# A change to a kernel

A Trainium2 kernel in raw Bass. Each change is traced through the code before it is run; then its result is given, and at the end why.

## The kernel

This version passes the check below. Parts that the changes do not touch are left out, as marked.

~~~python
from contextlib import ExitStack
import concourse.bass as bass
from concourse import mybir
ALU = mybir.AluOpType
ACT = mybir.ActivationFunctionType
AXX = mybir.AxisListType.X
F32 = mybir.dt.float32
BF16 = mybir.dt.bfloat16
I32 = mybir.dt.int32
U32 = mybir.dt.uint32
P = 128
D = 128
B = 32
T = 64
NT = B * T // P
S = 1601
KF = S // P
SR = S - KF * P
NK = KF + 1
# ... lines 20 to 23 left out
def wait(eng, sem, count):
    if isinstance(count, int) and count <= 0:
        return
    eng.wait_ge(sem, count + CREDIT)
# ... lines 28 to 31 left out
class Kernel:
# ... lines 33 to 35 left out
    def sb(self, name, shape, dt=F32, ctx=None):
        return (ctx or self.ctx).enter_context(self.nc.sbuf_tensor("sb_" + name, shape, dt))
    def ps(self, name, shape, dt=F32, ctx=None):
        return (ctx or self.ctx).enter_context(self.nc.psum_tensor("ps_" + name, shape, dt))
    def sem(self, name):
        s = self.nc.alloc_semaphore(name=name)
        self.stage.append(s)
        return s
# ... lines 44 to 63 left out
    k.hn = k.sb("hn", [P, NT, D])
    k.hT = k.sb("hT", [P, NT * P])
# ... lines 66 to 68 left out
    k.ident = k.sb("ident", [P, P])
# ... lines 70 to 72 left out
    k.heads = k.sb("heads", [P, 16])
    k.subhead = k.sb("subhead", [P, 4])
# ... lines 75 to 77 left out
    k.quad = k.sb("quad", [P, 4])
# ... lines 79 to 148 left out
def norm_vector(k, v, s, src=None, dst=None, gain=None, shift=None):
# ... lines 150 to 166 left out
        v.tensor_tensor(dst[:, :, :], dst[:, :, :], shift[:, :].unsqueeze(1).to_broadcast([P, NT, D]), ALU.add).then_inc(s["norm"], NT)
# ... lines 168 to 170 left out
def norm_tensor(k, pe, s, banks, src=None):
# ... lines 172 to 180 left out
def norm_scalar(k, act, s, banks):
    for c in range(NT // 4):
        act.wait_ge(s["turned"], c + 1)
        act.activation(k.hT[:, 512 * c:512 * c + 512], banks[c % 2][:, :], ACT.Copy).then_inc(s["copied"], 1)
def stage_xattn0(k, s):
    nc, d = k.nc, k.dram
    H, DH, G = 16, 8, 4
    SCALE = DH ** -0.5
    HQ = H * T
# ... lines 190 to 194 left out
    PIECES = (0, 1, 2, 0, 1, 0)
    GROUPS = ((0, 1024), (1024, S))
    ctx = ExitStack()
    sb = lambda n, s, dt=F32: k.sb("a0_" + n, s, dt, ctx)
# ... lines 199 to 202 left out
    KD = [nc.dram_tensor(f"a0_KD{i}", (len(PIECES), P, S), BF16, kind="Internal").ap() for i in range(2)]
# ... lines 204 to 208 left out
    V = [sb(f"V{i}", [P, NK, D]) for i in range(2)]
    PTs = sb("PT", [P, 4, HQ])
    PT = [PTs[:, i, :] for i in range(4)]
    acc = sb("acc", [P, HQ])
    QT = k.hn[:, :, :].rearrange("p n d -> p (n d)")
# ... lines 214 to 228 left out
    M = k.ps("a0_M", [P, 512], F32, ctx)
# ... lines 230 to 253 left out
    with nc.Block() as block:
        @block.sync
        def _(sp):
# ... lines 257 to 277 left out
            def spread(lo, hi, sem):
                for r, part in enumerate((0, 0, 0, 1, 1, 2)):
                    sp.dma_start(QP[16 * r:16 * r + 16, :, lo:hi], QD[part][:, lo:hi].rearrange("(w i) s -> i w s", i=16)).then_inc(sem, 16)
# ... lines 281 to 330 left out
            def add(b, a, j):
                wait(pool, s["exp"], NK * b + j + 1)
                if j == 1:
                    wait(pool, s["sum"], b)
                    first = PT[slot(a, 0)]
                else:
                    wait(pool, s["acc"], (PTILE - 1) * b + j - 1)
                    first = acc
                pool.tensor_tensor(acc[:, :], first[:, :], PT[slot(a, j)][:, :], ALU.add).then_inc(s["acc"], 1)
# ... lines 340 to 365 left out
        def _(act):
            act.wait_ge(s["w"], 1)
            act.activation(k.w0Ta[:, :], PVf, ACT.Copy).then_inc(s["wc"], 1)
            def turned(b, a, c):
                c0, n = ccols(c)
                wait(act, s["tt"], 4 * b + c + 1)
                if c == 0:
                    wait(act, s["vp"], 4 * (b - 1))
                act.activation(CT[a][:, c0:c0 + n], bank(b, c)[:, 0:n], ACT.Copy).then_inc(s["ct"], 1)
# ... lines 375 to 384 left out
            def values(b, a, c):
# ... lines 386 to 394 left out
            def probs(b, a, j):
                g = NK * b + j
                n = wcols(j)
                wait(act, s["sc"], g + 1)
                wait(act, s["pv"], g - last_use(a, j) + 1)
                if added(b, a, j) is not None:
                    wait(act, s["acc"], added(b, a, j))
                act.activation(PT[slot(a, j)][0:n, :], SC[(a + j) % 2][0:n, :], ACT.Exp).then_inc(s["exp"], 1)
# ... lines 403 to 453 left out
        def _(v):
            v.tensor_scalar(bqs[:, :], k.bq[:, :], SCALE, None, ALU.mult).then_inc(s["wc"], 1)
# ... lines 456 to 471 left out
            def tops(b, u):
                wait(v, s["as"], NU * b + u + 1)
                if u < 24:
                    p, c = u % NP, u // NP
                    v.tensor_reduce(mx[:, p, c:c + 1], A[u % 2][:, :], AXX, ALU.max).then_inc(s["am"], 1)
                else:
                    h = 4 * (u - 24)
                    v.tensor_reduce(mx[:, h:h + 4, 3], A[u % 2][:, 0:4 * SR].rearrange("q (p s) -> q p s", s=SR), AXX, ALU.max)\
                     .then_inc(s["am"], 1)
            def top(b):
# ... lines 482 to 562 left out
        def _(pe):
# ... lines 564 to 566 left out
            def turn(b, a, c):
                bk = bank(b, c)
                early = isinstance(b, int) and b <= 2
                if c == 0:
                    pe.wait_ge(s[f"ld{a}"], 16 * (b - a) + 32)
                    wait(pe, s["v"], (0, 4, 7)[b] if early else 4 * b - 3)
                elif c == 3 and not early:
                    wait(pe, s["v"], 4 * b - 2)
                elif c >= depth(b):
                    wait(pe, s["ct"], 4 * b + c - depth(b) + 1)
                for j in range(4 * c, min(4 * c + 4, NK)):
                    src = C[a][:, j, :] if j < KF else CR[a][:, :]
                    m = wcols(j)
                    mm = pe.transpose(bk[:, P * (j % 4):P * (j % 4) + m], src, k.ident[0:m, 0:m])
                mm.then_inc(s["tt"], 1)
# ... lines 582 to 589 left out
            def values(b, a, c):
# ... lines 591 to 604 left out
            def tops(b, a, u):
# ... lines 606 to 619 left out
            def top(b):
# ... lines 621 to 625 left out
            def scores(b, a, j):
                g = NK * b + j
                m = wcols(j)
                if j == 0:
                    wait(pe, s["mx"], b + 1)
                wait(pe, s["exp"], g - 1)
                for p in range(NP):
                    mm = pe.matmul(SC[(a + j) % 2][0:m, P * p:P * p + P], KS[a][0:ROWS, p, P * j:P * j + m], QS[a][0:ROWS, p, :], start=True, stop=True)
                mm.then_inc(s["sc"], 1)
            def products(b, a, j):
                m = wcols(j)
                wait(pe, s["exp"], NK * b + j + 1)
                if j == 0:
                    wait(pe, s["pvc"], b)
                    wait(pe, s["v"], 8 if isinstance(b, int) and b == 0 else 4 * b + 4)
                for g in range(4):
                    mm = pe.matmul(PV[32 * g:32 * g + 32, 0, :], V[a][0:m, j, 32 * g:32 * g + 32],
                                   PT[slot(a, j)][0:m, G * T * g:G * T * g + G * T], start=(j == 0), stop=(j == NK - 1))
                if j >= PTILE:
                    for g in range(4):
                        mm = pe.matmul(PV[32 * g:32 * g + 32, 1, :], k.ones[0:m, 0:32],
                                       PT[slot(a, j)][0:m, G * T * g:G * T * g + G * T], start=False, stop=False, skip_group_check=True)
                mm.then_inc(s["pv"], 1)
# ... lines 649 to 731 left out
class Core:
    def __init__(self, k, tag, ctx, same_mask):
        self.k = k
        two = lambda n, sh: [k.sb(f"{tag}_{n}{a}", sh, F32, ctx) for a in range(2)]
# ... lines 736 to 757 left out
    def sums(self, pe, s, i):
        for a in range(2):
            wait(pe, s["lu"], 2 * i + a + 1)
            pe.matmul(self.T1[a][:, :, :], self.k.SL[:, :], self.E[a][:, :, :], start=True, stop=True).then_inc(s["cum"], 1)
# ... lines 762 to 797 left out
    def spread(self, v, s, i, ld):
        bc = lambda m: m[:, :].unsqueeze(1).to_broadcast([P, 4, P])
        for a in range(2):
            v.tensor_tensor(self.E[a][:, :, :], bc(self.k.U), ld[a].unsqueeze(2).to_broadcast([P, 4, P]), ALU.mult).then_inc(s["lu"], 1)
# ... lines 802 to 804 left out
        gs = [(a, 2 * i + a) for a in range(2)]
# ... lines 806 to 830 left out
        gs = [(a, 2 * i + a) for a in range(2)]
# ... lines 832 to 886 left out
def stage_delta0(k, s):
    nc, d = k.nc, k.dram
    ctx = ExitStack()
    sb = lambda n, s, dt=F32: k.sb("a1_" + n, s, dt, ctx)
    NG = NT // 4
    W = sb("W", [P, 2, D])
# ... lines 893 to 900 left out
    V = sb("V", [P, NT, D])
# ... lines 902 to 908 left out
    two = lambda n, sh: [sb(f"{n}{a}", sh) for a in range(2)]
# ... lines 910 to 912 left out
    flat = lambda t: t[:, :, :].rearrange("p a b -> p (a b)")
    Gp, Qp, T1, Wp = core.PP[0][:, 0], core.PP[0][:, 1], core.T1[0], core.W[0]
    PP, Sm = core.PP[1], flat(core.W[1])
# ... lines 916 to 974 left out
                v.tensor_copy(V[:, 2 * c:2 * c + 2, :], (PP[:, 0], PP[:, 1])[c % 2][:, 0:2, :]).then_inc(s["vc"], 1)
                v.tensor_copy(gb[:, :, 2 * c:2 * c + 2], (PP[:, 0], PP[:, 1])[c % 2][:, 2, 0:4].rearrange("p (j w) -> p w j", w=2)).then_inc(s["vc"], 1)
# ... lines 977 to 1070 left out
MOE_SEMS = ("up", "ge", "dn", "ax")
ROUTE_SEMS = ("lg", "r", "re")
# ... lines 1073 to 1110 left out
        mm = pe.matmul(logits[:, n, :], k.hT[:, P * n:P * n + P], w[:, :], start=True, stop=True)
# ... lines 1112 to 1114 left out
        sb = lambda n, sh, dt=F32: k.sb(f"{tag}_{n}", sh, dt, ctx)
        self.k, self.FB, self.up, self.down, self.func = k, FB, up, down, func
        self.H = [sb(f"H{i}", [P, FB, 512]) for i in range(2)]
# ... lines 1118 to 1173 left out
def stage_moe0(k, s):
    nc, d = k.nc, k.dram
    ctx = ExitStack()
    sb = lambda n, s, dt=F32: k.sb("a2_" + n, s, dt, ctx)
# ... lines 1178 to 1186 left out
    LG = k.ps("a2_L", [P, NT, E8], F32, ctx)
    banks = [m.Dn[i][:, :, :].rearrange("p j d -> p (j d)") for i in range(2)]
    with nc.Block() as block:
# ... lines 1190 to 1198 left out
        def turn(i):
            if i < E8:
                return [up[:, FB * i + f, :] for f in range(FB)], upT[:, FB * i:FB * i + FB, :]
            e = i - E8
            return [dn[:, e, P * f:P * f + P] for f in range(FB)], dnT[:, FB * e:FB * e + FB, :]
# ... lines 1204 to 1214 left out
                v.tensor_copy(turn(i)[1].rearrange("p f d -> p (f d)"), m.U[i % 4][:, :]).then_inc(s["wc"], 1)
# ... lines 1216 to 1244 left out
def stage_xattn1(k, s):
    nc, d = k.nc, k.dram
    H, DH = 8, 64
    HQ = H * T
# ... lines 1249 to 1255 left out
    sb = lambda n, s, dt=F32: k.sb("a3_" + n, s, dt, ctx)
# ... lines 1257 to 1261 left out
    QT = sb("QT", [P, B, H, T])
# ... lines 1263 to 1267 left out
    R = sb("R", [P, D])
# ... lines 1269 to 1286 left out
    M = k.ps("a3_M", [P, 512], F32, ctx)
# ... lines 1288 to 1294 left out
    PT = [sb(f"PT{i}", [P, 2 * HQ]) for i in range(4)]
# ... lines 1296 to 1305 left out
    with nc.Block() as block:
# ... lines 1307 to 1326 left out
        def _(pool):
# ... lines 1328 to 1347 left out
            def normalise(b, a):
                wait(pool, s["rc"], 4 * (b + 1))
                heads = lambda t: t[:, :].rearrange("p (h t) -> p h t", t=T)
                pool.tensor_tensor(on[:, :, T * a:T * a + T], heads(pvs), heads(rs), ALU.mult).then_inc(s["on"], 1)
            def sums(b, a, three):
# ... lines 1353 to 1394 left out
        def _(act):
# ... lines 1396 to 1409 left out
            def turned(b, a, c):
                c0, n = 512 * c, (512 if c < 3 else SR)
                bk = tbank(b, c)
                wait(act, s["tt"], 4 * b + c + 1)
                act.activation(XT[a][:, c0:c0 + n], bk[:, 0:n], ACT.Identity, bias=k.ident[:, 0:1], scale=keep[:, :]).then_inc(s["xt"], 1)
                act.activation(XTb[a][:, c0:c0 + n], bk[:, 0:n], ACT.Identity, bias=k.ident[:, 0:1], scale=keep[:, :]).then_inc(s["xb"], 1)
# ... lines 1416 to 1434 left out
            def probs(b, a, u):
                g = NB * b + u
                wait(act, s["sc"], g + 1)
                wait(act, s["pv"], g - 3)
                wait(act, s["acc"], added(b, u))
                m = rows(tiles(u)[0])
                n = HQ * len(tiles(u))
                act.activation(PT[u % 4][0:m, 0:n], SC[u % 2][0:m, 0:n], ACT.Exp).then_inc(s["exp"], 1)
# ... lines 1443 to 1482 left out
        def _(v):
# ... lines 1484 to 1492 left out
            v.tensor_scalar(k.rstd[:, :], k.mv[:, :, 1], LN_EPS, None, ALU.add).then_inc(s["n2"], 1)
# ... lines 1494 to 1501 left out
            v.tensor_tensor(k.hn[:, :, :], k.hn[:, :, :], blB[:, :].unsqueeze(1).to_broadcast([P, NT, D]), ALU.add).then_inc(s["n2"], 1)
# ... lines 1503 to 1516 left out
            def norm(b, a):
# ... lines 1518 to 1522 left out
            def tops(b, u):
                wait(v, s["as"], NU * b + u + 1)
                if u < 12:
                    v.tensor_reduce(mx[:, u % 4, u // 4:u // 4 + 1], A[u % 2][:, :], AXX, ALU.max).then_inc(s["am"], 1)
                else:
                    p0, n = (0, 3) if u == 12 else (3, 1)
                    w = SK - 3 * 512
                    v.tensor_reduce(mx[:, p0:p0 + n, 3], A[u % 2][:, 0:n * w].rearrange("q (p s) -> q p s", s=w), AXX, ALU.max)\
                     .then_inc(s["am"], 1)
            def top(b, a):
# ... lines 1533 to 1548 left out
            def add(pair):
                wait(v, s["y"], pair + 1)
                xs = k.x[:, bass.ds(pair, 1), :].rearrange("p o d -> p (o d)")
                v.tensor_tensor(xs, xs, M[:, 0:D], ALU.add).then_inc(s["x"], 1)
# ... lines 1553 to 1604 left out
        def _(pe):
# ... lines 1606 to 1634 left out
            def turn(b, a, c, pair=None):
                wait(pe, s["z"], NK * b + min(4 * c + 4, NK))
                if isinstance(b, int) and b < 2:
                    wait(pe, s["xb"], 4 * b + c - 1)
                elif c == 1 and not (isinstance(b, int) and b == 2):
                    wait(pe, s["rc"], 4 * (b - 2))
                elif c == 2 and pair is not None:
                    wait(pe, s["x"], pair)
                else:
                    wait(pe, s["xb"], 4 * b + c)
                for j in range(4 * c, min(4 * c + 4, NK)):
                    m = wcols(j)
                    mm = pe.transpose(tbank(b, c)[:, P * (j % 4):P * (j % 4) + m], C[a][0:m, j, :], k.ident[0:m, 0:m])
                mm.then_inc(s["tt"], 1)
# ... lines 1649 to 1651 left out
            def tops(b, a, u):
# ... lines 1653 to 1670 left out
            def top(b):
# ... lines 1672 to 1675 left out
            def scores(b, a, u):
# ... lines 1677 to 1691 left out
            def products(b, a, u):
                wait(pe, s["exp"], NB * b + u + 1)
                if u == 0:
                    if isinstance(b, int) and b == 0:
                        wait(pe, s["xb"], 8)
                    wait(pe, s["pvc"], b)
                    wait(pe, s["lat"], b + 1)
                    wait(pe, s["xn"], 2 * b + 2)
                for i, j in enumerate(tiles(u)):
                    m = rows(j)
                    mm = pe.matmul(PV[:, :], XN[a][0:m, j, :], PT[u % 4][0:m, HQ * i:HQ * i + HQ], start=(j == 0), stop=(j == NK))
                mm.then_inc(s["pv"], 1)
# ... lines 1704 to 1769 left out
def stage_delta1(k, s):
    nc, d = k.nc, k.dram
    H, DK, DV, KP_ = 4, 24, 48, 32
    KD, VD = H * DK, H * DV
# ... lines 1774 to 1776 left out
    sb = lambda n, sh, dt=F32: k.sb("a4_" + n, sh, dt, ctx)
    Win = sb("Win", [P, 2, P])
    cw = sb("cw", [P, 2, 4])
    cb = sb("cb", [P, 2])
# ... lines 1781 to 1793 left out
    n2 = sb("n2", [P, NT, 2 * H])
    t1, t2, t3, t4, ld, beta = (sb(n, [P, NT, H]) for n in ("t1", "t2", "t3", "t4", "ld", "beta"))
    two = lambda n, sh: [sb(f"{n}{a}", sh) for a in range(2)]
# ... lines 1797 to 1803 left out
    flat = lambda t: t[:, :, :].rearrange("p a b -> p (a b)")
    Gp, Qp, T1, Wb = core.PP[0][:, 0], core.PP[0][:, 1], core.T1[0], core.W[0]
    Sm = flat(core.W[1])
    QO, KO, VO, GO, AO = 0, KD, 2 * KD, 2 * KD + VD, 2 * KD + 2 * VD
    with nc.Block() as block:
# ... lines 1809 to 1832 left out
        def _(act):
# ... lines 1834 to 1836 left out
            act.activation(flat(Wc), Sm[0:VD // 2, 0:2 * D], ACT.Copy).then_inc(s["wfc"], 1)
            norm_scalar(k, act, s["n"], [flat(Gp), flat(Qp)])
            for g in range(8):
                i, c = g // 4, g % 4
                act.wait_ge(s["xz"], g + 1)
                act.activation(ZP[:, i, 8 * c:8 * c + 8, 1:T + 1], flat((T1, Wb)[g % 2]).rearrange("p (b t) -> p b t", t=T), ACT.Copy)\
                   .then_inc(s["xzc"], 1)
            for i in range(2):
                act.wait_ge(s[f"cv{i}"], 4)
                act.activation(XS[:, i, :], XS[:, i, :], ACT.Silu, bias=cb[:, i:i + 1]).then_inc(s[f"sl{i}"], 1)
# ... lines 1847 to 1849 left out
            act.activation(n2[:, :, :], n2[:, :, :], ACT.Sqrt).then_inc(s["l2s"], 1)
            act.wait_ge(s["g1"], 3)
            act.activation(t2[:, :, :], t1[:, :, :], ACT.Abs).then_inc(s["g2"], 1)
            act.wait_ge(s["g2"], 1)
            act.activation(t2[:, :, :], t2[:, :, :], ACT.Exp, scale=-1.0).then_inc(s["g2"], 1)
            act.activation(beta[:, :, :], beta[:, :, :], ACT.Exp, scale=-1.0).then_inc(s["g3"], 1)
            act.activation(alog[:, :], alog[:, :], ACT.Exp).then_inc(s["g3"], 1)
            act.wait_ge(s["l2"], 6)
            def front(i):
                for a in range(2):
                    g = 2 * i + a
                    wait(act, s["kt"], g - 1)
                    act.activation(kq[a][:, :, :], KP[:, bass.ds(g, 1), :, :, :].rearrange("p o w h c -> p (o w) (h c)"), ACT.Copy).then_inc(s["cp"], 1)
                for a in range(2):
# ... lines 1864 to 1866 left out
                    act.activation(kqT[a][:, :, :].rearrange("p w t -> p (w t)"), flat(core.W[a])[:, 0:2 * P], ACT.Copy).then_inc(s["ktc"], 1)
            def pair(i, more):
                for a in range(2):
                    g = 2 * i + a
                    wait(act, s["w4"], g - 1)
                    act.activation(vg[a][:, :, :], PR[:, bass.ds(g, 1), VO:VO + VD].rearrange("p o (h c) -> p (o h) c", c=DV), ACT.Copy)\
# ... lines 1873 to 1881 left out
            with act.Fori(0, NT // 2 - 1) as i:
                pair(i, True)
            pair(NT // 2 - 1, False)
            for n in range(NT):
# ... lines 1886 to 1888 left out
                act.activation(oT[n % 2][:, :, :], (T1, Wb)[n % 2][0:VD // 2, 0:2, :], ACT.Copy).then_inc(s["otc"], 1)
        @block.vector
        def _(v):
            norm_vector(k, v, s["n"])
            v.wait_ge(s["ldw"], 16 * 17)
# ... lines 1894 to 1905 left out
            for n in range(NT):
                v.wait_ge(s["pj"], n + 1)
                b0, b1 = ((flat(Gp), flat(Qp)), (flat(T1), flat(Wb)))[n % 2]
# ... lines 1909 to 1911 left out
            v.tensor_tensor(t1[:, :, :], PR[:, :, AO:AO + H], dtb[:, :].unsqueeze(1).to_broadcast([P, NT, H]), ALU.add).then_inc(s["g1"], 1)
            v.tensor_tensor(beta[:, :, :], PR[:, :, AO + H:W3], bb[:, :].unsqueeze(1).to_broadcast([P, NT, H]), ALU.add).then_inc(s["g1"], 1)
            v.wait_ge(s["g1"], 2)
            v.tensor_scalar(t3[:, :, :], t1[:, :, :], 0.0, None, ALU.max).then_inc(s["g1"], 1)
            v.tensor_tensor(SQ[:, :, 0:2 * KD], PR[:, :, 0:2 * KD], PR[:, :, 0:2 * KD], ALU.mult).then_inc(s["l2"], 1)
            v.wait_ge(s["l2"], 1)
            v.tensor_reduce(n2[:, :, :], SQ[:, :, 0:2 * KD].rearrange("p n (h c) -> p n h c", c=DK), AXX, ALU.add).then_inc(s["l2"], 1)
            v.wait_ge(s["l2"], 2)
            v.tensor_scalar(n2[:, :, :], n2[:, :, :], 1e-6, None, ALU.add).then_inc(s["l2"], 1)
            v.wait_ge(s["l2"], 3)
            v.reciprocal(n2[:, :, :], n2[:, :, :]).then_inc(s["l2"], 1)
            v.wait_ge(s["l2s"], 1)
            v.wait_ge(s["kz"], 1)
            for w, o in ((0, KO), (1, QO)):
                v.tensor_tensor(KP[:, :, w, :, 0:DK], PR[:, :, o:o + KD].rearrange("p n (h c) -> p n h c", c=DK),
                                n2[:, :, o // DK:o // DK + H].unsqueeze(3).to_broadcast([P, NT, H, DK]), ALU.mult).then_inc(s["l2"], 1)
# ... lines 1928 to 1930 left out
            v.reciprocal(beta[:, :, :], beta[:, :, :]).then_inc(s["g4"], 1)
            v.wait_ge(s["g2"], 2)
            v.wait_ge(s["g1"], 3)
            softplus_vector(v, s["sp"], t2[:, :, :], t1[:, :, :], t4[:, :, :], t3[:, :, :])
            v.scalar_tensor_tensor(out=ld[:, :, :], in0=t3[:, :, :], scalar=-1.0,
                                   in1=alog[:, :].unsqueeze(1).to_broadcast([P, NT, H]), op0=ALU.mult, op1=ALU.mult).then_inc(s["g4"], 1)
            v.wait_ge(s["g4"], 3)
            def front(i):
                for a in range(2):
                    wait(v, s["ktc"], 2 * i + a + 1)
                    wait(v, s["gq"], 2 * i + a - 1)
                    for w in range(2):
                        v.tensor_tensor(X4[a][:, w, :, :], kqT[a][:, w, :].unsqueeze(1).to_broadcast([P, H, P]),
                                        k.quad[:, :].unsqueeze(2).to_broadcast([P, H, P]), ALU.mult).then_inc(s["kx"], 1)
            def spread(i):
                for a in range(2):
                    v.tensor_copy(ldg[a][:, :], ld[:, bass.ds(2 * i + a, 1), :].rearrange("p o h -> p (o h)")).then_inc(s["ll"], 1)
                wait(v, s["ll"], 2 * i + 2)
                core.spread(v, s, i, [t[:, :] for t in ldg])
            def pair(i, more):
                gs = [(a, 2 * i + a) for a in range(2)]
                for a, g in gs:
                    v.tensor_copy(beg[a][:, :], beta[:, bass.ds(g, 1), :].rearrange("p o h -> p (o h)")).then_inc(s["lb"], 1)
# ... lines 1954 to 1959 left out
                if more:
                    spread(i + 1)
                for a, g in gs:
                    wait(v, s["w4"], g + 1)
                    v.tensor_tensor(ug[a][:, :, :], core.W[a][:, :, 0:DV], beg[a][:, :].unsqueeze(2).to_broadcast([P, H, DV]), ALU.mult).then_inc(s["u"], 1)
                for a, g in gs:
                    wait(v, s["oo"], g + 1)
                    v.tensor_copy(OA[:, bass.ds(g, 1), :].rearrange("p o (h c) -> p (o h) c", c=DV), core.W[a][:, :, 0:DV]).then_inc(s["oc"], 1)
            spread(0)
            front(0)
            with v.Fori(0, NT // 2 - 1) as i:
# ... lines 1971 to 1973 left out
            heads = lambda t: t.rearrange("p n (h c) -> p n h c", c=DV)
            O4, S4 = heads(OA[:, :, :]), heads(SQ[:, :, :])
            v.tensor_tensor(SQ[:, :, :], OA[:, :, :], OA[:, :, :], ALU.mult).then_inc(s["o1"], 1)
            v.wait_ge(s["o1"], 1)
            v.tensor_reduce(t1[:, :, :], S4, AXX, ALU.add).then_inc(s["o1"], 1)
            v.wait_ge(s["o1"], 2)
            v.tensor_scalar(t1[:, :, :], t1[:, :, :], 1.0 / DV, LN_EPS, ALU.mult, ALU.add).then_inc(s["o1"], 1)
            v.tensor_tensor(S4, heads(PR[:, :, GO:GO + VD]), gn[:, :].unsqueeze(1).unsqueeze(1).to_broadcast([P, NT, H, DV]), ALU.mult)\
# ... lines 1982 to 1986 left out
            v.tensor_tensor(O4, O4, t1[:, :, :].unsqueeze(3).to_broadcast([P, NT, H, DV]), ALU.mult).then_inc(s["o1"], 1)
# ... lines 1988 to 1992 left out
        def _(pe):
            pe.wait_ge(s["ldw"], 16 * 17)
            for i in range(2):
                mm = pe.transpose(Sm[:, 96 * i:96 * i + 96], Wso[:, i, :], k.ident[0:96, 0:96])
            mm.then_inc(s["wt"], 1)
            pe.wait_ge(s["wc"], 1)
            for i in range(2):
                mm = pe.matmul(Sm[0:96, D * i:D * i + D], WsoT[:, i, :], Wo[:, 0, :], start=True, stop=True)
            mm.then_inc(s["wf"], 1)
            norm_tensor(k, pe, s["n"], [flat(Gp), flat(Qp)])
            for g in range(8):
                i, c = g // 4, g % 4
                pe.wait_ge(s["n"]["copied"], c + 1)
                if g >= 2:
                    pe.wait_ge(s["xzc"], g - 1)
                pe.matmul(flat((T1, Wb)[g % 2]), Win[:, i, :], k.hT[:, 512 * c:512 * c + 512], start=True, stop=True).then_inc(s["xz"], 1)
            pe.wait_ge(s["sl0"], 1)
            pe.wait_ge(s["xzc"], 8)
            for n in range(NT):
                if n >= 2:
                    pe.wait_ge(s["pjc"], 2 * (n - 1))
                b0, b1 = ((flat(Gp), flat(Qp)), (flat(T1), flat(Wb)))[n % 2]
# ... lines 2015 to 2019 left out
            def front(i):
                for a in range(2):
# ... lines 2022 to 2024 left out
                    for w in range(2):
                        mm = pe.transpose(core.W[a][:, w, :], kq[a][:, w, :], k.ident[:, :])
                    mm.then_inc(s["kt"], 1)
            def pair(i, more):
                gs = [(a, 2 * i + a) for a in range(2)]
                for a, g in gs:
                    wait(pe, s["kx"], 4 * i + 2 * a + 2)
# ... lines 2032 to 2047 left out
                if more:
                    core.sums(pe, s, i + 1)
# ... lines 2050 to 2054 left out
            core.sums(pe, s, 0)
            front(0)
            with pe.Fori(0, NT // 2 - 1) as i:
                pair(i, True)
            pair(NT // 2 - 1, False)
            pe.wait_ge(s["o1"], 6)
            wait(pe, s["oc"], NT)
            def turned(n):
                if n >= 2:
                    pe.wait_ge(s["otc"], n - 1)
                for i in range(2):
                    mm = pe.transpose((T1, Wb)[n % 2][0:96, i, :], OA[:, n, 96 * i:96 * i + 96], k.ident[:, :])
                mm.then_inc(s["ot"], 1)
            turned(0)
            pe.wait_ge(s["sl1"], 1)
            for n in range(NT):
                if n + 1 < NT:
                    turned(n + 1)
                pe.wait_ge(s["otc"], n + 1)
                if n >= 2:
                    pe.wait_ge(s["x"], n - 1)
                y = (Gp, Qp)[n % 2][:, 0, :]
                for i in range(2):
                    pe.matmul(y, oT[n % 2][:, i, :], Wc[:, i, :], start=(i == 0), stop=False)
# ... lines 2079 to 2086 stand in the diff
    return s
def stage_ffn1(k, s):
    nc, d = k.nc, k.dram
    H, DH, KVH, Q4 = 16, 8, 4, P // B
    KD = KVH * DH
    ctx = ExitStack()
    sb = lambda n, sh, dt=F32: k.sb("a5_" + n, sh, dt, ctx)
    g1, b1, g2, b2 = (sb(n, [P, D]) for n in ("g1", "b1", "g2", "b2"))
    Wqr = sb("Wqr", [P, D])
    Wkvr = sb("Wkvr", [2 * KD, D])
    Wpr = sb("Wpr", [P, D])
    Wpp = sb("Wpp", [P, 4, KVH, DH])
    WqT, WpT, WkT = (sb(n, [P, P]) for n in ("WqT", "WpT", "WkT"))
    WkvT = sb("WkvT", [P, 2 * KD])
    Wrr = sb("Wrr", [E8, D])
    WrT = sb("WrT", [P, E8])
    W1 = sb("W1", [P, E8, 2 * P])
# ... lines 2104 to 2115 stand in the diff
    banks = [m.Dn[i][:, :, :].rearrange("p j d -> p (j d)") for i in range(2)]
    SB, OB = m.U[0:2], m.U[2:4]
    hb = lambda t: t[:, :].rearrange("p (h q) -> p h q", q=B)
    flat = lambda t: t[:, :, :].rearrange("p a b -> p (a b)")
    with nc.Block() as block:
# ... lines 2121 to 2130 stand in the diff
            sp.dma_start(Wkvr[:, :], d["L1_ffn_qkv_weight"][P:P + 2 * KD, :]).then_inc(s["ldw"], 16)
            sp.dma_start(Wpr[:, :], d["L1_ffn_proj_weight"]).then_inc(s["ldw"], 16)
# ... lines 2133 to 2138 stand in the diff
            for q in range(Q4):
                pool.wait_ge(s["cm"], q + 1)
                pool.affine_select(out=cmask[B * q:B * q + B, :], in_=cmask[B * q:B * q + B, :], compare_op=ALU.is_ge,
# ... lines 2142 to 2161 stand in the diff
            act.wait_ge(s["wt"], 1)
            act.activation(WqT[:, :], LG[:, 0:P], ACT.Copy).then_inc(s["wc"], 1)
            act.activation(WpT[:, :], LG[:, P:2 * P], ACT.Copy).then_inc(s["wc"], 1)
            act.activation(WkvT[:, :], LG[:, 2 * P:2 * P + 2 * KD], ACT.Copy).then_inc(s["wc"], 1)
            act.activation(WrT[:, :], LG[:, 3 * P:3 * P + E8], ACT.Copy).then_inc(s["wc"], 1)
            norm_scalar(k, act, s["n1"], banks)
            for c in range(NT // 4):
                act.wait_ge(s["q"], 2 * c + 1)
                act.activation(QT[:, 512 * c:512 * c + 512], SB[c % 2][:, :], ACT.Copy, scale=DH ** -0.5).then_inc(s["qc"], 1)
# ... lines 2171 to 2251 stand in the diff
        @block.tensor
        def _(pe):
            pe.wait_ge(s["ldw"], 16 * 10)
            pe.wait_ge(s["wk"], 1)
            pe.transpose(LG[:, 0:P], Wqr[:, :], k.ident[:, :])
            pe.transpose(LG[:, P:2 * P], Wpp[:, :, :, :].rearrange("p h k d -> p (h k d)"), k.ident[:, :])
            pe.transpose(LG[:, 2 * P:2 * P + 2 * KD], Wkvr[:, :], k.ident[0:2 * KD, 0:2 * KD])
            pe.transpose(LG[:, 3 * P:3 * P + E8], Wrr[:, :], k.ident[0:E8, 0:E8]).then_inc(s["wt"], 1)
            norm_tensor(k, pe, s["n1"], banks, Y)
            pe.wait_ge(s["wc"], 4)
            pe.wait_ge(s["wk"], 2)
            for c in range(NT // 4):
                pe.wait_ge(s["n1"]["copied"], c + 1)
                if c >= 2:
                    pe.wait_ge(s["qc"], 2 * (c - 1))
                h = k.hT[:, 512 * c:512 * c + 512]
# ... lines 2268 to 2302 stand in the diff
def store_sems(k):
    return {"stored": k.sem("stored")}
def stage_store(k, s):
    nc = k.nc
    with nc.Block() as block:
        @block.sync
        def _(sp):
            by_token = k.dram["out"].rearrange("b (n q) d -> q b n d", q=P // B)
            for q in range(P // B):
                sp.dma_start(by_token[q], k.x[B * q:B * q + B, :, :]).then_inc(s["stored"], 16)
            sp.wait_ge(s["stored"], 16 * (P // B))
def program(nc, dram):
    stages = [(setup_sems, stage_setup), (xattn0_sems, stage_xattn0), (delta0_sems, stage_delta0), (moe0_sems, stage_moe0),
              (xattn1_sems, stage_xattn1), (delta1_sems, stage_delta1), (ffn1_sems, stage_ffn1), (store_sems, stage_store)]
    with ExitStack() as ctx:
        k = Kernel(nc, ctx, dram)
        for sems, body in stages:
            k.run(sems, body)
INPUTS = [
    "x", "ctx_1024", "mask_BxS2_ik0",
    "L0_xattn_Wq", "L0_xattn_bq", "L0_xattn_Wk", "L0_xattn_bk", "L0_xattn_Wv", "L0_xattn_bv", "L0_xattn_Wo", "L0_xattn_bo",
# ... lines 2324 to 2332 left out
def kernel(**inputs):
# ... lines 2334 to 2338 left out
    for name in INPUTS:
        a = np.ascontiguousarray(inputs[name])
        arrays[f"in_{name}_dram"] = a
        dram[name] = nc.dram_tensor(f"in_{name}_dram", a.shape, mybir.dt.from_np(a.dtype), kind="ExternalInput").ap()
    dram["out"] = nc.dram_tensor("out_0_dram", (B, T, D), F32, kind="ExternalOutput").ap()
# ... lines 2344 to 2346 left out
~~~

## The check

Each version is built for the chip and then run in the instruction-level simulator with its race detector on. The run must end, and the outputs must be finite and agree with the reference within bounds. A version can fail by a data race, a semaphore race, a deadlock, NaN or inf, wrong values, a read of memory that it has not written, or a refusal by the build. The simulator fills memory that was never written with NaN and refuses most reads of bytes that still belong to an earlier tile.

## Change 1, to the kernel above

~~~diff
--- before.py
+++ after.py
@@ -2079,8 +2079,8 @@
                 pe.matmul(y, XS[:, 1, P * n:P * n + P], Wo[:, 1, :], start=False, stop=True).then_inc(s["y"], 1)
     ctx.close()
 def ffn1_sems(k):
-    s = {n: k.sem("a5_" + n) for n in ROUTE_SEMS + ("st", "ldx", "ldw", "cm", "wt", "wc", "wk", "q", "qc", "v", "vc", "h", "xh")}
-    for n in MOE_SEMS + ("kx", "qs", "vx", "sc", "dm", "dx", "ds", "ex", "su", "rc", "pn", "pt", "pv", "mo", "r1", "r2", "zt", "zc", "pr", "hx"):
+    s = {n: k.sem("a5_" + n) for n in ROUTE_SEMS + ("st", "sth", "ldx", "ldh", "ldw", "cm", "cb", "wt", "wc", "wk", "q", "qc", "v", "vc", "vz", "xh")}
+    for n in MOE_SEMS + ("kp", "ka", "sc", "dx", "ds", "ex", "su", "rc", "pt", "pv", "r2", "nr", "zt", "zc", "pr", "hx"):
         s[n] = k.counted("a5_" + n)
     for n in ("n", "n1", "n2"):
         s[n] = norm_sems(k, "a5" + n)
@@ -2104,12 +2104,18 @@
     W2 = sb("W2", [P, 2 * E8, D])
     cmask = sb("cmask", [P, B])
     Y = sb("Y", [P, NT, D])
+    HP = sb("HP", [P, NT, D])
+    HD = nc.dram_tensor("a5_HD", (B * T, D), F32, kind="Internal").ap()
+    KH = 10
     QT, KT = sb("QT", [P, NT * P]), sb("KT", [P, NT * P])
-    V = sb("V", [P, NT, KD])
+    tok = lambda q, g: q[:, :].rearrange("p (b t) -> p t b", t=T)[:, Q4 * g:Q4 * g + Q4, :]
+    cmb = sb("cmb", [B, H, B], BF16)
+    rep4 = sb("rep4", [B, Q4, B], BF16)
+    vx = sb("vx", [P, NT, Q4, KVH, KD])
+    kx = [sb(f"kx{i}", [P, Q4, H, B]) for i in range(4)]
     two = lambda n, sh: [sb(f"{n}{i}", sh) for i in range(2)]
-    qs, kx, vx = two("qs", [P, P]), two("kx", [P, Q4, H, B]), two("vx", [P, Q4, KD])
-    Sm, PT, Om = (two(n, [P, H, B]) for n in ("Sm", "PT", "Om"))
-    mm_, R, R2, zs = two("mm", [P, H]), two("R", [P, 4 * B]), two("R2", [P, 4 * B]), two("zs", [P, P])
+    Sm, PT = (two(n, [P, H, B]) for n in ("Sm", "PT"))
+    top, sum_, R, zs = two("top", [P, H]), two("sum", [P, H]), two("R", [P, P]), two("zs", [P, P])
     m = Moe(k, "a5m", ctx, 2, lambda e, f: W1[:, e, P * f:P * f + P], lambda e, f: W2[:, 2 * e + f, :], ACT.Gelu_apprx_tanh)
     LG = k.ps("a5_L", [P, 512], F32, ctx)
     logits = LG[:, 0:NT * E8].rearrange("p (n e) -> p n e", e=E8)
@@ -2121,10 +2127,6 @@
         @block.sync
         def _(sp):
             sp.dma_start(d["out"].rearrange("b t d -> (b t) d").rearrange("(n p) d -> p n d", p=P), k.x[:, :, :]).then_inc(s["st"], 16)
-            sp.wait_ge(s["st"], 16)
-            by_token = d["out"].rearrange("b (n q) d -> q b n d", q=Q4)
-            for q in range(Q4):
-                sp.dma_start(k.x[B * q:B * q + B, :, :], by_token[q]).then_inc(s["ldx"], 16)
             for t, n in ((g1, "ln1_weight"), (b1, "ln1_bias"), (g2, "ln2_weight"), (b2, "ln2_bias")):
                 sp.dma_start(t[:, :], d["L1_ffn_" + n].partition_broadcast(P)).then_inc(s["ldw"], 16)
             sp.dma_start(Wqr[:, :], d["L1_ffn_qkv_weight"][0:P, :]).then_inc(s["ldw"], 16)
@@ -2133,6 +2135,16 @@
             sp.dma_start(Wrr[:, :], d["L1_ffn_router_weight"]).then_inc(s["ldw"], 16)
             sp.dma_start(W1[:, :, :], d["L1_ffn_moe_w1"].rearrange("e d f -> d e f")).then_inc(s["ldw"], 16)
             sp.dma_start(W2[:, :, :], d["L1_ffn_moe_w2"].rearrange("e (f p) d -> p (e f) d", p=P)).then_inc(s["ldw"], 16)
+            sp.wait_ge(s["n"]["norm"], NT)
+            sp.dma_start(HD.rearrange("(n p) d -> p n d", p=P), k.hn[:, :, :]).then_inc(s["sth"], 16)
+            sp.wait_ge(s["sth"], 16)
+            by_token = HD.rearrange("(b n q) d -> q b n d", b=B, q=Q4)
+            for q in range(Q4):
+                sp.dma_start(HP[B * q:B * q + B, :, :], by_token[q]).then_inc(s["ldh"], 16)
+            sp.wait_ge(s["st"], 16)
+            by_token = d["out"].rearrange("b (n q) d -> q b n d", q=Q4)
+            for q in range(Q4):
+                sp.dma_start(k.x[B * q:B * q + B, :, :], by_token[q]).then_inc(s["ldx"], 16)
         @block.gpsimd
         def _(pool):
             pool.memset(cmask[:, :], 0.0).then_inc(s["cm"], 1)
@@ -2142,20 +2154,13 @@
                                    fill=MASKED, base=0, pattern=[[-1, B]], channel_multiplier=1).then_inc(s["cm"], 1)
             pool.wait_ge(s["cm"], Q4 + 1)
             norm_pool(k, pool, s["n"])
+            pool.memset(vx[:, :, :, :, :], 0.0).then_inc(s["vz"], 1)
             norm_pool(k, pool, s["n1"])
             pool.wait_ge(s["qc"], NT // 2)
-            pool.wait_ge(s["vc"], 1)
-            with pool.Fori(0, NT // 2) as i:
-                gs = [(0, 2 * i), (1, 2 * i + 1)]
-                for a, g in gs:
-                    wait(pool, s["sc"], g - 1)
-                    pool.tensor_tensor(kx[a][:, :, :, :],
-                                    KT[:, bass.ds(g * P, P)].rearrange("p (t k) -> p t k", k=B).unsqueeze(2).to_broadcast([P, Q4, H, B]),
-                                    k.heads[:, :].unsqueeze(1).unsqueeze(3).to_broadcast([P, Q4, H, B]), ALU.mult).then_inc(s["kx"], 1)
-                for a, g in gs:
-                    wait(pool, s["pv"], g - 1)
-                    pool.tensor_tensor(vx[a][:, :, :], V[:, bass.ds(g, 1), :].to_broadcast([P, Q4, KD]),
-                                    k.quad[:, :].unsqueeze(2).to_broadcast([P, Q4, KD]), ALU.mult).then_inc(s["vx"], 1)
+            for g in range(NT):
+                wait(pool, s["sc"], g - 3)
+                pool.tensor_tensor(kx[g % 4][:, :, 0:KH, :], tok(KT, g).unsqueeze(2).to_broadcast([P, Q4, KH, B]),
+                                   k.heads[:, 0:KH].unsqueeze(1).unsqueeze(3).to_broadcast([P, Q4, KH, B]), ALU.mult).then_inc(s["kp"], 1)
             norm_pool(k, pool, s["n2"])
         @block.scalar
         def _(act):
@@ -2171,81 +2176,105 @@
                 act.wait_ge(s["q"], 2 * c + 2)
                 act.activation(KT[:, 512 * c:512 * c + 512], OB[c % 2][:, :], ACT.Copy).then_inc(s["qc"], 1)
             act.wait_ge(s["qc"], NT // 2)
-            with act.Fori(0, NT // 2) as i:
-                for a in range(2):
-                    g = 2 * i + a
-                    wait(act, s["sc"], g - 1)
-                    act.activation(qs[a][:, :], QT[:, bass.ds(g * P, P)], ACT.Copy).then_inc(s["qs"], 1)
-                for a in range(2):
-                    wait(act, s["ds"], 2 * i + a + 1)
-                    act.activation(Sm[a][:, :, :], Sm[a][:, :, :], ACT.Exp).then_inc(s["ex"], 1)
-                for a in range(2):
-                    g = 2 * i + a
-                    wait(act, s["zt"], g + 1)
-                    act.activation(zs[a][:, :], banks[a][:, 0:P], ACT.Copy).then_inc(s["zc"], 1)
+            def spread(g):
+                wait(act, s["sc"], g - 3)
+                for h in range(KH, H):
+                    act.activation(kx[g % 4][:, :, h, :], tok(KT, g), ACT.Identity, scale=k.heads[:, h:h + 1]).then_inc(s["ka"], 1)
+            def probs(g):
+                wait(act, s["ds"], g + 1)
+                act.activation(Sm[g % 2][:, :, :], Sm[g % 2][:, :, :], ACT.Exp).then_inc(s["ex"], 1)
+            def turned(g):
+                wait(act, s["zt"], g + 1)
+                act.activation(zs[g % 2][:, :], banks[g % 2][:, 0:P], ACT.Copy).then_inc(s["zc"], 1)
+            for g in range(4):
+                spread(g)
+            for g in range(2):
+                probs(g)
+            for g in range(4, 6):
+                spread(g)
+            for i in range(NT // 2):
+                for g in (2 * i + 2, 2 * i + 3):
+                    if g < NT:
+                        probs(g)
+                for g in (2 * i, 2 * i + 1):
+                    turned(g)
+                for g in (2 * i + 6, 2 * i + 7):
+                    if g < NT:
+                        spread(g)
             norm_scalar(k, act, s["n2"], banks)
             route_scalar(k, act, s, m)
             m.scalar(act, s)
         @block.vector
         def _(v):
-            v.wait_ge(s["ldx"], 16 * Q4)
             norm_vector(k, v, s["n"])
             v.wait_ge(s["n"]["norm"], NT)
             v.wait_ge(s["ldw"], 16 * 10)
             v.tensor_copy(Wpp[:, :, :, :], Wpr[:, :].rearrange("p (k h d) -> p h k d", k=KVH, h=4)).then_inc(s["wk"], 1)
+            v.wait_ge(s["cm"], Q4 + 1)
+            v.tensor_copy(cmb[:, :, :], cmask[0:B, :].unsqueeze(1).to_broadcast([B, H, B])).then_inc(s["cb"], 1)
+            v.tensor_copy(rep4[:, :, :], k.ident[0:B, 0:B].unsqueeze(1).to_broadcast([B, Q4, B])).then_inc(s["cb"], 1)
             norm_vector(k, v, s["n1"], k.hn, Y, g1, b1)
             v.wait_ge(s["wc"], 3)
             v.tensor_copy(WkT[:, :].rearrange("p (k r d) -> p k r d", k=KVH, r=4),
                           WkvT[:, 0:KD].rearrange("p (k d) -> p k d", d=DH).unsqueeze(2).to_broadcast([P, KVH, 4, DH])).then_inc(s["wk"], 1)
             v.wait_ge(s["v"], 1)
-            v.tensor_copy(flat(V), LG[:, :]).then_inc(s["vc"], 1)
-            v.wait_ge(s["qc"], NT // 2)
-            v.wait_ge(s["vc"], 1)
-            v.wait_ge(s["cm"], 5)
-            with v.Fori(0, NT // 2) as i:
-                gs = [(0, 2 * i), (1, 2 * i + 1)]
-                for a, g in gs:
-                    wait(v, s["sc"], g + 1)
-                    v.tensor_tensor(Sm[a][:, :, :], hb(SB[a]), cmask[:, :].unsqueeze(1).to_broadcast([P, H, B]), ALU.add).then_inc(s["dm"], 1)
-                for a, g in gs:
-                    wait(v, s["dm"], g + 1)
-                    v.tensor_reduce(mm_[a][:, :], Sm[a][:, :, :], AXX, ALU.max).then_inc(s["dx"], 1)
-                for a, g in gs:
-                    wait(v, s["dx"], g + 1)
-                    v.tensor_tensor(Sm[a][:, :, :], Sm[a][:, :, :], mm_[a][:, :].unsqueeze(2).to_broadcast([P, H, B]), ALU.subtract)\
-                     .then_inc(s["ds"], 1)
-                for a, g in gs:
-                    wait(v, s["ex"], g + 1)
-                    v.tensor_reduce(mm_[a][:, :], Sm[a][:, :, :], AXX, ALU.add).then_inc(s["su"], 1)
-                for a, g in gs:
-                    wait(v, s["su"], g + 1)
-                    v.reciprocal(mm_[a][:, :], mm_[a][:, :]).then_inc(s["rc"], 1)
-                for a, g in gs:
-                    wait(v, s["rc"], g + 1)
-                    v.tensor_tensor(Sm[a][:, :, :], Sm[a][:, :, :], mm_[a][:, :].unsqueeze(2).to_broadcast([P, H, B]), ALU.mult)\
-                     .then_inc(s["pn"], 1)
-                for a, g in gs:
-                    wait(v, s["pn"], g + 1)
-                    v.transpose(flat(PT[a]), flat(Sm[a])).then_inc(s["pt"], 1)
-                for a, g in gs:
-                    wait(v, s["pv"], g + 1)
-                    v.tensor_tensor(Om[a][:, :, :].rearrange("p (k h) q -> p k (h q)", k=KVH),
-                                    OB[a][:, :].rearrange("p (k f) -> p k f", k=KVH),
-                                    k.subhead[:, :].unsqueeze(2).to_broadcast([P, KVH, 4 * B]), ALU.mult).then_inc(s["mo"], 1)
-                for a, g in gs:
-                    wait(v, s["mo"], g + 1)
-                    v.tensor_reduce(R[a][:, :], Om[a][:, :, :].rearrange("p (k h) q -> p (h q) k", k=KVH), AXX, ALU.add).then_inc(s["r1"], 1)
-                for a, g in gs:
-                    wait(v, s["r1"], g + 1)
-                    v.transpose(R2[a][:, :], R[a][:, :]).then_inc(s["r2"], 1)
-                for a, g in gs:
-                    wait(v, s["pr"], g + 1)
-                    v.tensor_tensor(k.hn[:, bass.ds(g, 1), :].rearrange("p o d -> p (o d)"), k.hn[:, bass.ds(g, 1), :].rearrange("p o d -> p (o d)"),
-                                    banks[a][:, P:2 * P], ALU.add).then_inc(s["hx"], 1)
+            v.wait_ge(s["vz"], 1)
+            values = LG[:, :].rearrange("p (n c) -> p n c", c=KD)
+            for c in range(KVH):
+                cs = slice(DH * c, DH * c + DH)
+                v.tensor_tensor(vx[:, :, :, c, cs], values[:, :, cs].unsqueeze(2).to_broadcast([P, NT, Q4, DH]),
+                                k.quad[:, :].unsqueeze(1).unsqueeze(3).to_broadcast([P, NT, Q4, DH]), ALU.mult).then_inc(s["vc"], 1)
+            def tops(g):
+                wait(v, s["sc"], g + 1)
+                v.tensor_reduce(top[g % 2][:, :], hb(SB[g % 2]), AXX, ALU.max).then_inc(s["dx"], 1)
+            def less(g):
+                wait(v, s["dx"], g + 1)
+                v.tensor_tensor(Sm[g % 2][:, :, :], hb(SB[g % 2]), top[g % 2][:, :].unsqueeze(2).to_broadcast([P, H, B]), ALU.subtract)\
+                 .then_inc(s["ds"], 1)
+            def sums(g):
+                wait(v, s["ex"], g + 1)
+                v.transpose(flat(PT[g % 2]), flat(Sm[g % 2])).then_inc(s["pt"], 1)
+                v.tensor_reduce(sum_[g % 2][:, :], Sm[g % 2][:, :, :], AXX, ALU.add).then_inc(s["su"], 1)
+            def inverse(g):
+                wait(v, s["su"], g + 1)
+                v.reciprocal(sum_[g % 2][:, :], sum_[g % 2][:, :]).then_inc(s["rc"], 1)
+            def turn(g):
+                wait(v, s["pv"], g + 1)
+                v.transpose(R[g % 2][:, :], OB[g % 2][:, 0:P]).then_inc(s["r2"], 1)
+            def normalise(g):
+                wait(v, s["r2"], g + 1)
+                wait(v, s["rc"], g + 1)
+                r = R[g % 2][:, :].rearrange("p (h k d) -> p h k d", h=4, k=KVH)
+                by = sum_[g % 2][:, :].rearrange("p (k h) -> p h k", k=KVH).unsqueeze(3).to_broadcast([P, 4, KVH, DH])
+                v.tensor_tensor(r, r, by, ALU.mult).then_inc(s["nr"], 1)
+            def add(g):
+                wait(v, s["pr"], g + 1)
+                v.tensor_tensor(HP[:, g, :], HP[:, g, :], banks[g % 2][:, P:2 * P], ALU.add).then_inc(s["hx"], 1)
+            for f in (tops, less, sums, inverse):
+                for g in range(2):
+                    f(g)
+            v.wait_ge(s["ldh"], 16 * Q4)
+            for i in range(NT // 2):
+                now, then = (2 * i, 2 * i + 1), [g for g in (2 * i + 2, 2 * i + 3) if g < NT]
+                for g in then:
+                    tops(g)
+                for g in then:
+                    less(g)
+                for g in now:
+                    turn(g)
+                for g in now:
+                    normalise(g)
+                for g in then:
+                    sums(g)
+                for g in then:
+                    inverse(g)
+                for g in now:
+                    add(g)
             wait(v, s["hx"], NT)
-            v.tensor_tensor(k.x[:, :, :], k.x[:, :, :], k.hn[:, :, :], ALU.add).then_inc(s["xh"], 1)
+            v.wait_ge(s["ldx"], 16 * Q4)
+            v.tensor_tensor(k.x[:, :, :], k.x[:, :, :], HP[:, :, :], ALU.add).then_inc(s["xh"], 1)
             v.wait_ge(s["n1"]["turned"], NT // 4)
-            norm_vector(k, v, s["n2"], k.hn, Y, g2, b2)
+            norm_vector(k, v, s["n2"], HP, Y, g2, b2)
             route_vector(k, v, s, logits, None, m)
             v.wait_ge(s["xh"], 1)
             m.vector(v, s)
@@ -2268,35 +2297,52 @@
                 pe.matmul(SB[c % 2][:, :], WqT[:, :], h, start=True, stop=True).then_inc(s["q"], 1)
                 pe.matmul(OB[c % 2][:, :], WkT[:, :], h, start=True, stop=True).then_inc(s["q"], 1)
             for n in range(NT):
-                mm = pe.matmul(LG[:, KD * n:KD * n + KD], k.hT[:, P * n:P * n + P], WkvT[:, KD:2 * KD], start=True, stop=True)
+                mm = pe.matmul(LG[:, KD * n:KD * n + KD], tok(k.hT, n), WkvT[:, KD:2 * KD], start=True, stop=True)
             mm.then_inc(s["v"], 1)
             pe.wait_ge(s["qc"], NT // 2)
-            with pe.Fori(0, NT // 2) as i:
-                gs = [(0, 2 * i), (1, 2 * i + 1)]
-                for a, g in gs:
-                    wait(pe, s["qs"], g + 1)
-                    wait(pe, s["kx"], g + 1)
-                    wait(pe, s["dm"], g - 1)
+            pe.wait_ge(s["vc"], KVH)
+            pe.wait_ge(s["cb"], 2)
+            def scores(g):
+                wait(pe, s["kp"], g + 1)
+                wait(pe, s["ka"], (H - KH) * (g + 1))
+                wait(pe, s["ds"], g - 1)
+                o = SB[g % 2]
+                pe.matmul(o[:, :], rep4[:, :, :], cmb[:, :, :], start=True, stop=False)
+                q = tok(QT, g)
+                for t in range(Q4):
+                    mm = pe.matmul(o[B * t:B * t + B, :], q[:, t, :], kx[g % 4][:, t, :, :], start=False, stop=True)
+                mm.then_inc(s["sc"], 1)
+            def products(g):
+                wait(pe, s["pt"], g + 1)
+                wait(pe, s["r2"], g - 1)
+                for c in range(KVH):
                     for t in range(Q4):
-                        mm = pe.matmul(SB[a][B * t:B * t + B, :], qs[a][:, B * t:B * t + B], kx[a][:, t, :, :], start=True, stop=True)
-                    mm.then_inc(s["sc"], 1)
-                for a, g in gs:
-                    wait(pe, s["pt"], g + 1)
-                    wait(pe, s["vx"], g + 1)
-                    wait(pe, s["mo"], g - 1)
-                    for t in range(Q4):
-                        mm = pe.matmul(OB[a][B * t:B * t + B, :], vx[a][:, t, :], PT[a][:, :, :], start=True, stop=True)
-                    mm.then_inc(s["pv"], 1)
-                for a, g in gs:
-                    wait(pe, s["r2"], g + 1)
-                    wait(pe, s["hx"], g - 1)
-                    pe.transpose(banks[a][:, 0:P], R2[a][:, :], k.ident[:, :]).then_inc(s["zt"], 1)
-                for a, g in gs:
-                    wait(pe, s["zc"], g + 1)
-                    pe.matmul(banks[a][:, P:2 * P], zs[a][:, :], WpT[:, :], start=True, stop=True).then_inc(s["pr"], 1)
+                        mm = pe.matmul(OB[g % 2][B * t:B * t + B, 0:P], vx[:, g, t, c, :], PT[g % 2][:, 4 * c:4 * c + 4, :],
+                                       start=(c == 0), stop=(c == KVH - 1))
+                mm.then_inc(s["pv"], 1)
+            def turn(g):
+                wait(pe, s["nr"], g + 1)
+                wait(pe, s["zc"], g - 1)
+                pe.transpose(banks[g % 2][:, 0:P], R[g % 2][:, :], k.ident[:, :]).then_inc(s["zt"], 1)
+            def project(g):
+                wait(pe, s["zc"], g + 1)
+                wait(pe, s["hx"], g - 1)
+                pe.matmul(banks[g % 2][:, P:2 * P], zs[g % 2][:, :], WpT[:, :], start=True, stop=True).then_inc(s["pr"], 1)
+            for g in range(4):
+                scores(g)
+            for i in range(NT // 2):
+                now = (2 * i, 2 * i + 1)
+                for g in now:
+                    products(g)
+                for g in (2 * i + 4, 2 * i + 5):
+                    if g < NT:
+                        scores(g)
+                for g in now:
+                    turn(g)
+                for g in now:
+                    project(g)
             norm_tensor(k, pe, s["n2"], banks, Y)
             pe.wait_ge(s["n2"]["copied"], NT // 4)
-            pe.wait_ge(s["vc"], 1)
             route_tensor(k, pe, s, logits, WrT)
             m.tensor(pe, s)
     ctx.close()
~~~

### Trace

1. Hunks in order.
   - Semaphores: adds `sth`, `ldh`, `cb`, `vz`, `kp`, `ka`, `nr`; drops `h`, `qs`, `kx`, `vx`, `dm`, `mo`, `r1`, `pn`.
   - Buffers: adds `HP`, DRAM `HD`, `tok`, `cmb`, `rep4`, a large `vx`, four `kx`, `top` and `sum_`; drops `V`, `qs`, `Om`, `R2`, `mm_`.
   - Sync: the reload of `k.x` moves to the end, and `k.hn` goes through `HD` into `HP`.
   - GpSimd: clears `vx` and builds heads 0..9 of `kx` in an unrolled loop.
   - ScalarE: builds heads 10..15 and gets a new pipeline.
   - VectorE: bf16 mask operands, expanded `vx`, split softmax, late normalisation.
   - TensorE: mask added by matmul, four-part products, new order.

2. Layout. `HD` row 128n+p is token b*64+t. The reload view `(b n q)` puts token b*64+4n+q at partition 32q+b, tile n, which is also how `k.x` is reloaded. Does attention pick the same tokens? `tok(q, g)` yields t = 4g..4g+3, each with 32 batch entries at stride 64. For g=0 the columns are 0,64,..; for g=15, t=60..63. Row 32q+b agrees with `HP[:, g, :]`.

3. DMA order. `k.x` is overwritten after `s["n"]["norm"]` reaches NT and `st` reaches 16, so the norm and the store have read it. `HD` is read after `sth` reaches its full 16. `ldh` and `ldx` each take four DMAs and are waited for at 64, the full sum. `ldw` still has 4+6=10 transfers. Nothing printed in the stage writes `k.hn` after the first norm.

4. Space. `vx` is 16*4*4*32*4 = 32 KiB, `kx` 32 KiB, `HP` 8 KiB. Growth is near 48 KiB. The printed stage buffers with the two `H` tiles come to roughly 138 KiB if E8 is 8, plus 24 KiB for `x`, `hn` and `hT`. The remaining Moe and global tiles are left out, so no exact total forms; about 46 KiB of the usable 208 KiB remains for them.

5. `vx` values. GpSimd clears all of it and raises `vz`; VectorE waits for that, then writes slice `cs` of row c with V times `quad[:, t]`. Each operand has three free dims, with one PSUM input. PE waits `vc` at KVH=4, the exact number of increments. That wait also covers the later `logits` write into `LG`, so the removed wait is not missed.

6. Mask matmul. `rep4.T @ cmb` gives row (t,j), column (h,k) = cmask[j,k], the old addition. Both operands are bf16 and `cb` is waited for at 2. The cmask read follows `cm` at 5 = 1+4. MASKED's value is left out; a negative number that is large against the scores and within bf16's range survives bf16 and still gives exp 0. Could the four following matmuls lose the mask? The first has `start=True` over 128 partitions and 512 columns, so bits are set in all quadrants; the next four use `start=False` and add, per the Trainium skill's PSUM page. Whether the group check accepts one 128-row group closed by four 32-row stops is not shown; `skip_group_check` appears elsewhere for a region never opened, a different case.

7. Products. c is outer and t inner. At c=0 each t clears only its own quadrant; c=1..3 add. Does interleaving four groups in one bank break a sum? No: clears are per bank × quadrant (PSUM page), and the passing `PV` loop interleaves its quadrants likewise. Row 32t+8c+d holds kv head c and column (r,q) is head 4c+r, because the other 24 columns of that `vx` row are zero. The 32×32 block transpose gives R[32t+q, 32r+8c+d], matching view `(h k d)`. `sum_` as `(k h) -> h k` picks head 4k+h. WpT's rows are (h k d), so the projection agrees. Dividing after the product is the same algebra.

8. `kx` slots. Slot g%4 at g=4 waits `sc` >= 1, so scores(0) is done; at g=15, `sc` >= 12 means scores(11). Both writers wait thus and write disjoint heads. PE waits `kp` g+1 and `ka` 6(g+1); ScalarE raises six per g. Identity with a per-partition scale already occurs in xattn1.

9. PSUM banks. SB[g%2]: scores(g) waits `ds` g-1, so less(g-2), the last reader, is done. OB[g%2]: products(g) waits `r2` g-1. `banks[g%2]`: PE turn(g) waits only `nr` g+1 and `zc` g-1, having lost `hx`. Can it collide with VectorE add(g-2) reading columns P:2P? Take g=2: add(0) ends iteration 0; normalise(2) comes in iteration 1 and raises `nr` to 3. VectorE's queue is strict FIFO, so the read precedes that increment. For g=15, add(13) precedes normalise(15) likewise. project(g) waits both `zc` g+1 and `hx` g-1, so neither reader is active.

10. Reused SBUF.
    - `PT[g%2]`: sums(2) follows VectorE turn(0), which waited `pv` >= 1, so products(0) has read it. At the end, sums(15) follows turn(13).
    - `R[g%2]`: turn(2) waits `pv` >= 3; products(2) stands on PE behind the transpose of R for g=0, and matmuls complete in program order (TensorE page), so that read is over.
    - `zs[g%2]`: turned(2) waits `zt` 3, behind project(0) on PE.
    - `sum_`: sums(2) comes after normalise(0), and normalise(0) waits `rc` and `r2`. RAW pairs on VectorE wait `dx`, `su`, `rc`, `r2`.
    - Exp(2) waits `ds` 3, behind the two reads of `Sm[0]` in sums(0).

11. Progress. Prologue: PE scores(0,1), VectorE less(0,1), ScalarE probs(0,1), PE scores(2,3). Spread(4) needs `sc` 1. Iteration 0: products(0,1); scores(4) needs `ds` 3 from less(2), which VectorE runs before turn(0). probs(2,3) precede ScalarE's turned(0,1), so sums(2,3) can finish before add(0,1). Middle i=3: scores(10) needs spread(10), issued by ScalarE at the end of i=2. In i=7 `then` is empty and no scores remain; products(14) uses PT from sums(14) in i=6. No cycle appears.

12. Legality. `tok(k.hT, n)` and `rep4` are stationary operands with two free dims, 128 columns in all; dim 0 steps one row. VectorE transposes fp32 from PSUM, one PSUM input at an aligned address. The Trainium skill forbids neither, though no printed earlier line shows either exact form. The GpSimd work touches SBUF only.

13. Tail. `hx` at NT and `ldx` precede the addition to `k.x`; norm n2 then reads `HP`. `Y` is rewritten after `n1` `turned`. Counted names use `wait`, plain ones use `wait_ge`, consistently.

14. Weighing. No failing access is established. The riskiest new access is TensorE's transpose into `banks[g%2]` without the old `hx` wait, closed by `wait(pe, s["nr"], g + 1)` and VectorE's order. Residual risk is the group check, operand forms and unseen space. The forecast is that it passes.

Verdict before the run: it passes the check (chance of passing: 82 in 100).

### Result

The version was refused by the build.

~~~text
AssertionError: matmul: the stationary operand (lhsT) lowers to [[2048, 128], [1, 4], [64, 32]], which must be a [K, M] pattern with exactly one free dimension (got 3 dims including the partition dim); slice or rearrange lhsT so its free dims merge (the compiler back end: "RHS AP can only have one free dimension")
  line 2366, in program: k.run(sems, body)
  line 57, in run: body(self, s)
  line 2281, in stage_ffn1: @block.tensor
  line 2300, in _: mm = pe.matmul(LG[:, KD * n:KD * n + KD], tok(k.hT, n), WkvT[:, KD:2 * KD], start=True, stop=True)
~~~

## Trying a fix

The build wants one free dimension in `lhsT`. In the message [2048, 128] is `hT`'s row step and its partitions; [1, 4] and [64, 32] are the free dims of `tok(k.hT, n)`: four t at step 1, then 32 batch entries at step 64. One step cannot walk both, so no rearrangement merges them. The change set this off by replacing the contiguous slice `k.hT[:, P * n:P * n + P]`. A repair must still put token (b, 4n+q) in row 32q+b. Four matmuls do it, each taking one t at step 64 and writing rows 32t to 32t+31, as `scores` does with `q[:, t, :]`. Permuting `hT` would also reorder QT and KT. `rep4[:, :, :]` is likewise 3-D but contiguous, so `flat(rep4)` merges it explicitly.

~~~diff
--- before.py
+++ after.py
@@ -2298,5 +2298,6 @@
                 pe.matmul(OB[c % 2][:, :], WkT[:, :], h, start=True, stop=True).then_inc(s["q"], 1)
             for n in range(NT):
-                mm = pe.matmul(LG[:, KD * n:KD * n + KD], tok(k.hT, n), WkvT[:, KD:2 * KD], start=True, stop=True)
+                for t in range(Q4):
+                    mm = pe.matmul(LG[B * t:B * t + B, KD * n:KD * n + KD], tok(k.hT, n)[:, t, :], WkvT[:, KD:2 * KD], start=True, stop=True)
             mm.then_inc(s["v"], 1)
             pe.wait_ge(s["qc"], NT // 2)
@@ -2308,5 +2309,5 @@
                 wait(pe, s["ds"], g - 1)
                 o = SB[g % 2]
-                pe.matmul(o[:, :], rep4[:, :, :], cmb[:, :, :], start=True, stop=False)
+                pe.matmul(o[:, :], flat(rep4), cmb[:, :, :], start=True, stop=False)
                 q = tok(QT, g)
                 for t in range(Q4):
~~~

Each stationary operand now has one free dim: 32 columns at step 64, or 128 at step 1. Every values matmul is a whole group of its own, so clearing bits in its quadrant harms no earlier column, and `v` is still raised once, after the last matmul. The refusal came before `scores` was built, so the group check on the 128-row mask matmul closed by four 32-row stops remains the main risk. Passing is more likely than not. Chance of passing: 73 in 100.

The patched version failed with a data race.

~~~text
RaceCondition: Single-core race (core 0)
WRITE(sb_a5_sum0) without proper synchronization with prior op READ(sb_a5_sum0) which is DVE instruction #4405, but this WRITE is only synchronized with DVE instructions through #4404.
Prior Instruction I-13785 : DVE TensorTensor wait:S[a5_rc]>=5 out=[dt.float32@sb_a5_R0_set:[[128, 128], [1, 128]]] in=[dt.float32@sb_a5_R0_set:[[128, 128], [1, 128]], dt.float32@sb_a5_sum0_set:[[16, 128], [1, 4], [4, 4], [0, 8]]] op=AluOpType.mult  update:S[a5_nr]++1
Current Instruction I-13791 : DVE TensorReduce out=[dt.float32@sb_a5_sum0_set:[[16, 128], [1, 16]]] in=[dt.float32@sb_a5_Sm0_set:[[512, 128], [32, 16], [1, 32]]] op=AluOpType.add axis=AxisListType.X  update:S[a5_su]++1
~~~

### A second try, on top of the first

The build refusal is gone; a race that it hid now shows. The prior op, which waits `rc` >= 5, is `normalise(4)`, a read of `sum0`, DVE #4405. The later reduce writes `sum0` again: `sums(6)`. It waits only `ex`, and VectorE's last proof about itself is `r2` >= 6 in `normalise(5)`, which reaches turn(5), #4404. Queue order alone, on which step 10 relied, does not count as that read being finished. The change set this off by giving `sum_` two buffers without a wait before reuse. A repair can wait for `nr` g-1, raised by `normalise(g-2)`, before the reduce. The other reuses have theirs: `top` through `sc` and `ds`, `Sm` through `su`, `R` through `pv` and `nr`, `PT` through `pv`.

~~~diff
--- before.py
+++ after.py
@@ -2235,4 +2235,5 @@
                 wait(v, s["ex"], g + 1)
                 v.transpose(flat(PT[g % 2]), flat(Sm[g % 2])).then_inc(s["pt"], 1)
+                wait(v, s["nr"], g - 1)
                 v.tensor_reduce(sum_[g % 2][:, :], Sm[g % 2][:, :, :], AXX, ALU.add).then_inc(s["su"], 1)
             def inverse(g):
~~~

At g=6 the new wait asks `nr` >= 5, which `normalise(4)` raises earlier in the same queue, so it closes the race and cannot deadlock; at g=0 and 1 the count is not positive and no wait is made. `normalise(5)` may already have raised `nr` to 6, but on one engine and after the counted increment, as with `su` and `rc`. A later race in the tail or a wrong value remains possible; passing is likely. Chance of passing: 85 in 100.

The patched version passed the check.

The pass, with no chip run, confirms that splitting the V projection and waiting on `nr` cure both faults for the check. `flat(rep4)` was not tested alone. The change keeps its parts; the reduce gives up running ahead of `nr`. The wait could stand before the transpose too. The second try guessed CREDIT, whose value stands in lines left out, as 0: waits use `count + CREDIT`, so `rc` >= 5 means `normalise(4 - CREDIT)`, and its tile numbers rest on that guess; the missing wait is the same at any value.

## Why change 1 failed

The build's own message gives the deciding rule: the free dims of `lhsT` must merge into one, which needs outer step = inner step times inner count. Before the change `k.x` was reordered ahead of the norm, so a plain slice of `hT` already held a tile.

For the race, the rule is that a rewrite on VectorE needs a wait reaching the last reader, or an explicit drain after it. `wait(v, s["pn"], g + 1)` gave `mm_` that. `mm_` had two buffers as well, so the buffer count that the second try names is not what changed; the change dropped that wait and put none before the rewrite of `sum_`.

On a chip. The build refuses this version, so no program exists and nothing reaches a chip.

The trace in hindsight. Step 12 went wrong. It looked at `tok(k.hT, n)`, saw "two free dims, 128 columns in all", and closed on "The Trainium skill forbids neither". It took finding no ban as leave for two free dims in a stationary operand. The same step put `rep4[:, :, :]` in one class with it, though its steps 32 and 1 with counts 4 and 32 merge into one run, since 32 = 1*32. Writing out steps for both operands would have set them apart. Step 2 checked only which tokens `tok` selects, not whether its view can be a stationary operand.

Step 10 went wrong on `sum_`. It took "sums(2) comes after normalise(0)" as enough, and the waits it named belong to normalise(0) itself; none of them shows that its read has finished. Asking which wait ahead of the reduce counts `nr` would have shown that there was none. In step 9 the order holds because PE waits for an increment raised later on VectorE than the read. The patched version gives `sums` a wait of the same kind.

To carry over. When a change puts a rearranged view in the stationary slot of a matmul, write its [step, count] pairs after slicing and check that the free dims merge into one (outer step = inner step times inner count). A correct element order and a total of 128 columns do not show that. When a buffer is reused on one engine, name the wait that covers its last reader; queue order alone did not satisfy the race detector on VectorE.
